# A change to a kernel

A Trainium2 kernel in raw Bass. Each change is traced through the code before it is run; then its result is given, and at the end why.

## The kernel

This version passes the check below. Parts that the changes do not touch are left out, as marked.

~~~python
from contextlib import ExitStack
import numpy as np
import concourse.bass as bass
from concourse import mybir
from concourse.alu_op_type import AluOpType as ALU
ACT = mybir.ActivationFunctionType
F32 = mybir.dt.float32
F32R = mybir.dt.float32r
I32 = mybir.dt.int32
AX = mybir.AxisListType
P = 128
B, T, D = 4, 1024, 128
TB = T // P
NT = B * TB
G4 = 4
EPS = 1e-5
E0, H0 = 8, 512
CAP = int(B * T / E0 * 1.25)
ST = CAP // P
NSLOT = E0 * CAP
NH, DH = 16, 64
HD = NH * DH
HG = 4
NG = NH // HG
E1, MR = 16, 32
NS, MS = 2, 64
MB = E1 * MR // P
# ... lines 28 to 42 left out
class Sync:
    def __init__(self, nc, ctx):
        self.nc = nc
        mk = lambda n, e: Engine(n, e, ctx.enter_context(nc.semaphore(f"done_{n}")))
# ... lines 47 to 51 left out
    def mark(self, name, e):
        self.marks[name] = (e, self.turn, e.k, e.base if isinstance(e.base, int) else None)
# ... lines 54 to 67 left out
    def need(self, waiter, *names, apart=False):
        latest = {}
        for name in names:
            if name in self.marks:
                e, v = self.value(name)
                latest[e.name] = max(latest.get(e.name, (e, v)), (e, v), key=lambda x: x[1])
        waits = []
        for e, v in latest.values():
            key = (id(waiter), e.name)
            turn, done = self.waited.get(key, (-1, (0, 0)))
            if turn == self.turn and done >= v:
                continue
            self.waited[key] = (self.turn, v)
            waits.append((e.sem, e.base + v[1] if v[0] else v[1]))
        if apart and any(not isinstance(value, int) for _, value in waits):
            waits = [(sem, value if isinstance(value, int) else waiter.to_reg(value)) for sem, value in waits]
            waiter.wait_ge(next(e.sem for e in self.all if e.eng is waiter), 1)
        for sem, value in waits:
            waiter.wait_ge(sem, value)
    def need_apart(self, waiter, *names):
        self.need(waiter, *names, apart=True)
    def loop(self, first, last, body):
        def counted(n):
            self.turn += 1
            before = [e.k for e in self.all]
            body(n)
            return [e.k - b for e, b in zip(self.all, before)]
        for e in self.all:
            e.base += e.k
            e.k = 0
        got = counted(first)
        for e, g in zip(self.all, got):
            e.per = g
        start = [e.base + g for e, g in zip(self.all, got)]
        with self.nc.Fori(first + 1, last) as n:
            for e, s in zip(self.all, start):
                e.base, e.k = n * e.per + (s - (first + 1) * e.per), 0
            again = counted(n)
            assert again == got, (got, again)
        for e, s in zip(self.all, start):
            e.base, e.k = s + (last - first - 1) * e.per, 0
        self.turn += 1
        for m, (e, turn, k, base) in list(self.marks.items()):
            if turn == self.turn - 1 and base is None:
                self.marks[m] = (e, turn, k - e.per, e.base)
# ... lines 113 to 115 left out
class Kernel:
    def __init__(self, nc, ctx, io):
        self.nc, self.ctx, self.io = nc, ctx, io
        self.mem, self.outer, self.scratch = ctx, [], {}
        self.s = Sync(nc, ctx)
        self.pe, self.act, self.dve, self.pool, self.sp = nc.tensor, nc.scalar, nc.vector, nc.gpsimd, nc.sync
        self.psum = ctx.enter_context(nc.psum_tensor("psum", [P, 8, 512], F32))
        self.bank = [self.psum[:, i, :] for i in range(8)]
        self.dma_sems, self.dma_total = {}, {}
    def sb(self, name, shape, dt=F32):
        return self.mem.enter_context(self.nc.sbuf_tensor(f"sb_{name}", shape, dt))
    def phase(self):
        self.outer.append(self.mem)
        self.mem = ExitStack()
        self.scratch = {}
    def end_phase(self):
        for waiter in (self.pe, self.act, self.dve, self.pool, self.sp):
# ... lines 133 to 137 left out
    def V(self, name, ins):
        self.s.did(name, self.s.dve, ins)
    def S(self, name, ins):
        self.s.did(name, self.s.act, ins)
    def M(self, name, ins):
        self.s.did(name, self.s.pe, ins)
    def GP(self, name, ins):
        self.s.did(name, self.s.pool, ins)
    def load(self, name, out, in_, queue=None):
        sem = self.ctx.enter_context(self.nc.semaphore(f"dma_{name}"))
        self.dma_sems[name] = sem
        self.dma_total[name] = 16
        (queue or self.sp).dma_start(out, in_).then_inc(sem, 16)
    def loaded(self, waiter, *names):
        for name in names:
            waiter.wait_ge(self.dma_sems[name], self.dma_total[name])
    def stats(self, tag, tiles, buf):
        v, need, V = self.dve, self.s.need, self.V
        st, mv, y, h, t, nm = buf
        n = len(tiles)
        for i, x in enumerate(tiles):
            ins = v.bn_stats(st[:, i, :], x)
        V(f"{tag}.st", ins)
        yield DVE, 0.2 * n
        self.s.need_apart(v, f"{tag}.st")
        for i in range(n):
            ins = v.bn_aggr(mv[:, i, :], st[:, i, :])
        V(f"{tag}.mv", ins)
        yield DVE, 0.07 * n
        need(v, f"{tag}.mv")
        V(f"{tag}.v", v.tensor_scalar(t[:, 0:n], mv[:, 0:n, 1], EPS, None, ALU.add))
        V(f"{tag}.h", v.tensor_scalar(h[:, 0:n], mv[:, 0:n, 1], EPS, -0.5, ALU.add, ALU.mult))
        yield DVE, 0.15
        need(v, f"{tag}.v")
        V(f"{tag}.y", v.tensor_scalar(y[:, 0:n].bitcast(I32), t[:, 0:n].bitcast(I32), -0.5, 1597463007.0,
                                      ALU.mult, ALU.add))
        yield DVE, 0.07
        for _ in range(3):
            need(v, f"{tag}.y")
            V(f"{tag}.t", v.tensor_tensor(t[:, 0:n], y[:, 0:n], y[:, 0:n], ALU.mult))
            yield DVE, 0.07
            need(v, f"{tag}.t")
            V(f"{tag}.t", v.tensor_tensor(t[:, 0:n], t[:, 0:n], h[:, 0:n], ALU.mult))
            yield DVE, 0.07
            need(v, f"{tag}.t")
            V(f"{tag}.y", v.scalar_tensor_tensor(y[:, 0:n], t[:, 0:n], 1.5, y[:, 0:n], ALU.add, ALU.mult))
            yield DVE, 0.07
        need(v, f"{tag}.y")
        V(f"{tag}.nm", v.scalar_tensor_tensor(nm[:, 0:n], mv[:, 0:n, 0], -1.0, y[:, 0:n], ALU.mult, ALU.mult))
        yield DVE, 0.07
    def normed(self, name, tag, outs, tiles, buf, *free):
        _, _, y, _, _, nm = buf
        self.s.need_apart(self.act, f"{tag}.nm", *free)
        for i, (out, x) in enumerate(zip(outs, tiles)):
            ins = self.act.activation(out, x, ACT.Identity, scale=y[:, i:i + 1], bias=nm[:, i:i + 1])
        self.S(name, ins)
    def stat_buffers(self, tag, n):
        return (self.sb(f"{tag}_st", [P, n, 6]), self.sb(f"{tag}_mv", [P, n, 2]), self.sb(f"{tag}_y", [P, n]),
                self.sb(f"{tag}_h", [P, n]), self.sb(f"{tag}_t", [P, n]), self.sb(f"{tag}_nm", [P, n]))
    def setup(self):
        nc, io, v, s, pe = self.nc, self.io, self.dve, self.s, self.pe
        need, V, S, M = s.need, self.V, self.S, self.M
        sb = self.sb
        self.X = sb("x", [P, NT, D])
        self.cols = sb("cols", [P, io["cols"].shape[1]])
        self.consts = sb("consts", [P, io["consts"].shape[1]])
        self.rowsb = sb("rows", [P, io["rows"].shape[1]])
        self.mT = [sb(f"mt{i}", [P, 6, B]) for i in range(2)]
# ... lines 206 to 213 stand in the diff
        self.H2 = sb("h2", [P, NT, D])
        self.LG = sb("lg", [P, NT, E0])
        self.l0_route_buffers()
        self.phase()
        self.wmod = sb("wmod", [P, 6 * D])
        self.W0 = sb("w0", [P, 4 * D])
        self.WoT = sb("wo0", [P, D])
        self.load("cols", self.cols[:], io["cols"])
        self.load("consts", self.consts[:], io["consts"])
        self.load("wmod0", self.wmod[:], io["wmod0"], self.act)
        for b in range(B):
            self.load(f"x{b}", self.X[:, b * TB:(b + 1) * TB, :],
                      io["x"][b].rearrange("(c p) d -> p c d", p=P), self.act if b % 2 else self.sp)
            if b == 0:
                self.load("rows", self.rowsb[:], io["rows"].to_broadcast([P, io["rows"].shape[1]]))
                self.load("w0", self.W0[:], io["w0"], self.act)
        self.load("wo0", self.WoT[:], io["wo0"])
        at = 0
        self.c = {}
        for name, w in CONSTS:
            self.c[name] = self.consts[:, at:at + w]
            at += w
        at = 0
        for name, w in COLS:
            self.c[name] = self.cols[:, at:at + w]
            at += w
        at = 0
        for name, w in ROWS:
            self.c[name] = self.rowsb[:, at:at + w]
            at += w
        self.zero = sb("zero", [P, 10 * D])
        self.GP("zero", self.pool.memset(self.zero[:], 0.0))
        self.disp = nc.dram_tensor("disp", [NSLOT, D], F32).ap()
        self.eout = nc.dram_tensor("eout", [NSLOT + 1, D], F32).ap()
        need(self.sp, "zero")
        sem = self.ctx.enter_context(nc.semaphore("dma_zeroed"))
# ... lines 250 to 255 left out
        self.sp.dma_start(self.eout[NSLOT:NSLOT + 1, :], self.zero[0:1, 0:D]).then_inc(sem, 16)
        self.loaded(self.act, "cols")
        S("sc", self.act.activation(self.sc[:], self.c["cT"].rearrange("p (l b) -> p l b", l=2), ACT.Silu))
    def modulations(self, lay):
        v, s, pe, act = self.dve, self.s, self.pe, self.act
        need, V, S, M = s.need, self.V, self.S, self.M
        w, mT, mB = self.wmod, self.mT[lay], self.mB[lay]
# ... lines 263 to 301 left out
    def rotation(self):
        v, s, pe, act = self.dve, self.s, self.pe, self.act
        need, V, S, M = s.need, self.V, self.S, self.M
# ... lines 305 to 341 left out
        for k in range(2):
            for half in range(2):
                bk = self.bank[5 + half]
# ... lines 345 to 353 left out
        sb = self.sb
        self.qT = sb("q_t", [P, NT * P])
        self.uT = sb("u_t", [P, NT * P])
        self.xn = sb("xn", [P, G4, D])
        self.hT = sb("h_t", [P, G4 * P])
# ... lines 359 to 374 left out
    def l0_stats(self, b):
        tiles = [self.X[:, b * TB + i, :] for i in range(TB)]
        at = slice(b * TB, (b + 1) * TB)
# ... lines 378 to 380 left out
    def l0_normed(self, b, half):
        n0 = b * TB + half * G4
        _, _, y, _, _, nm = self.stA
        self.s.need_apart(self.act, f"ln1.{b}", "l0.xT")
        for i in range(G4):
            ins = self.act.activation(self.xn[:, i, :], self.X[:, n0 + i, :], ACT.Identity,
                                      scale=y[:, bass.ds(n0 + i, 1)], bias=nm[:, bass.ds(n0 + i, 1)])
        self.S("l0.xn", ins)
    def l0_keys(self, b, half):
        v, s, pe, act, bank = self.dve, self.s, self.pe, self.act, self.bank
        need, V, S, M = s.need, self.V, self.S, self.M
        n0 = b * TB + half * G4
        sl = tokens(n0, G4)
# ... lines 394 to 401 left out
        S("l0.hT", act.activation(self.hT[:], bank[0], ACT.Identity, scale=at1(self.mT[0][:, 1, :], b),
                                  bias=at1(self.mT[0][:, 0, :], b)))
        yield ACTE, 0.7
        for j, bk in ((0, bank[3]), (1, bank[0])):
# ... lines 406 to 446 left out
        both = bank[5][:, 0:2 * D].rearrange("p (k d) -> p k d", k=2)
# ... lines 448 to 452 left out
        need, v = self.s.need, self.dve
# ... lines 454 to 456 left out
        need, v = self.s.need, self.dve
# ... lines 458 to 461 left out
    def l0_queries(self, b, half):
        v, s, pe, act, bank = self.dve, self.s, self.pe, self.act, self.bank
        need, V, S, M = s.need, self.V, self.S, self.M
        n0 = b * TB + half * G4
        sl = tokens(n0, G4)
# ... lines 467 to 482 left out
    def l0_output(self, b, half):
        v, s, pe, act, bank = self.dve, self.s, self.pe, self.act, self.bank
        need, V, S, M = s.need, self.V, self.S, self.M
        n0 = b * TB + half * G4
        sl = tokens(n0, G4)
# ... lines 488 to 510 left out
    def l0_moe_input(self, b, half):
        v, s, pe, act, bank = self.dve, self.s, self.pe, self.act, self.bank
        need, V, S, M = s.need, self.V, self.S, self.M
        n0 = b * TB + half * G4
        tiles = [self.X[:, n0 + i, :] for i in range(G4)]
# ... lines 516 to 558 left out
    def layer0_attention(self):
# ... lines 560 to 563 left out
        def body(b, first=False, last=False):
            if not first:
                before = [self.l0_output(b - 1, 1), self.l0_moe_input(b - 1, 0)]
            self.together(self.l0_queries(b, 0), *([] if first else before),
                          None if last else self.l0_keys(b + 1, 0),
                          self.l0_route(b - 2) if not isinstance(b, int) or b > 1 else None,
                          self.l0_stats(3) if first else None)
            self.l0_out_weights(b)
            self.together(self.l0_queries(b, 1), self.l0_output(b, 0),
                          None if first else self.l0_moe_input(b - 1, 1),
                          None if last else self.l0_keys(b + 1, 1))
            if not last:
                self.l0_close_state()
# ... lines 577 to 594 left out
        v, need, V = self.dve, self.s.need, self.V
# ... lines 596 to 626 left out
        sb = self.sb
        self.top = [sb(f"top{k}", [P, NT]) for k in range(2)]
        self.oh = [sb(f"oh{k}", [P, TB, E0]) for k in range(2)]
        self.label, self.seq, self.pre, self.rwk = (sb(f"rt_{x}", [P, TB, E0]) for x in ("label", "seq", "pre", "wk"))
# ... lines 631 to 634 left out
    def l0_route(self, b):
        v, s, pe, bank = self.dve, self.s, self.pe, self.bank
        need, V, M = s.need, self.V, self.M
# ... lines 638 to 646 left out
        flat = label[:].rearrange("p n e -> p (n e)")
        at, w = 2 * D, TB * E0
# ... lines 649 to 677 left out
        for k in range(2):
# ... lines 679 to 700 left out
            V(f"r0.slot{k}", v.tensor_copy(self.slot[k][:, bt], sf[:]))
            yield small
    def l0_dispatch(self, b):
        g = self.pool
        self.s.need(g, "r0.slot0", "r0.slot1", "l0.H2")
        if b == 0:
            self.loaded(g, "zeroed")
            self.dma_sems["dispatched"] = self.ctx.enter_context(self.nc.semaphore("dma_dispatched"))
            self.dma_total["dispatched"] = 2 * NT * 16
        for n in range(b * TB, (b + 1) * TB):
            for k in range(2):
                g.indirect_dma_start(out=self.disp, out_offset=bass.IndirectOffsetOnAxis(
                    ap=self.slot[k][:, n:n + 1], axis=0), in_=self.H2[:, n, :], in_offset=None,
                    bounds_check=NSLOT - 1, oob_is_err=False).then_inc(self.dma_sems["dispatched"], 16)
    def l0_weights(self):
        v, s, act = self.dve, self.s, self.act
        need, V, S = s.need, self.V, self.S
        V("r0.d", v.tensor_tensor(self.w0[1][:], self.top[1][:], self.top[0][:], ALU.subtract))
# ... lines 719 to 721 left out
        self.load("wmod1", self.wmod[:], self.io["wmod1"])
# ... lines 723 to 725 left out
        need(v, "r0.w")
        V("r0.w", v.reciprocal(self.w0[0][:], self.w0[0][:]))
        need(v, "r0.w")
        V("r0.w", v.tensor_tensor(self.w0[1][:], self.w0[1][:], self.w0[0][:], ALU.mult))
# ... lines 730 to 737 stand in the diff
        ws = sb("e_ws", [P, 2, 2, 2, H0], F32R)
        hs = sb("e_hs", [P, NB, CAP])
        sg = sb("e_sg", [P, CAP])
        y = sb("e_y", [P, ST, D])
        sem = lambda n: self.ctx.enter_context(nc.semaphore(n))
# ... lines 743 to 748 left out
        def load_weights(e, i):
            sp.dma_start(w12[:, i, 0, :], io["w1"][e]).then_inc(s_w[i], 16)
            sp.dma_start(w12[:, i, 1, :], io["w2"][e]).then_inc(s_w[i], 16)
        def load_w3(e, i):
            sp.dma_start(w3[:, i, :, :], io["w3"][e].rearrange("(m p) d -> p m d", p=P)).then_inc(s_w3[i], 16)
        def load_slots(e, i):
            sp.dma_start(xe[:, i, :, :], self.disp[bass.ds(e * CAP, CAP), :].rearrange("(a p) d -> p a d", p=P)
                         ).then_inc(s_x[i], 16)
        def split_weights(m, use, i):
            cols = slice(m * P, (m + 1) * P)
            act.wait_ge(s_w[i], use * 32)
            need(act, f"e.mm{i}")
            S("e.wh", act.copy(ws[:, i, 0, :, cols], w12[:, i, :, cols]))
            need(v, "e.wh")
            V(f"e.ws{i}", v.tensor_tensor(ws[:, i, 1, :, cols], w12[:, i, :, cols],
                                          ws[:, i, 0, :, cols].bitcast(F32), ALU.subtract))
        def turn_slots(use, i):
            pe.wait_ge(s_x[i], use * 16)
            need(pe, "e.xT")
            for a in range(ST):
                bk, col = (6, a) if a < 4 else (7, 0)
                ins = pe.transpose(bank[bk][:, col * P:(col + 1) * P], xe[:, i, a, :], self.c["ident"])
            M("e.tr", ins)
            s.mark(f"e.tr{i}", s.pe)
# ... lines 773 to 778 left out
        def product(out, w, i, m, cols):
            for k, (wp, xp) in enumerate(((0, 0), (0, 1), (1, 0))):
                ins = pe.matmul(out, ws[:, i, wp, w, m * P:(m + 1) * P], xT[:, i, xp, cols],
                                start=(k == 0), stop=(k == 2))
            return ins
# ... lines 784 to 792 left out
        def body(pair, last=False):
            for i in range(2):
# ... lines 795 to 800 left out
                for m in range(NB):
                    for half in range(2):
# ... lines 803 to 807 left out
                        S(f"e.sg{half}", act.activation(sg[:, cols], bank[2 * half][:, 0:HC], ACT.Silu))
                        need(v, f"e.sg{half}", f"e.mm{i}", "e.down")
                        V(f"e.h{half}", v.tensor_tensor(hs[:, m, cols], bank[2 * half + 1][:, 0:HC], sg[:, cols],
                                                        ALU.mult))
                    if more:
                        split_weights(m, pair + 1 + i, 1 - i)
                if more:
                    turn_slots(pair + 1 + i, 1 - i)
                need(pe, "e.h0", "e.h1")
                pe.wait_ge(s_w3[i], (pair + 1) * 16)
                for a in range(ST):
                    bk, col = (4, a) if a < 4 else (5, 0)
                    need(pe, f"e.y{min(a, 4) // 4}")
                    for m in range(NB):
                        ins = pe.matmul(bank[bk][:, col * P:(col + 1) * P], hs[:, m, a * P:(a + 1) * P],
                                        w3[:, i, m, :], start=(m == 0), stop=(m == NB - 1))
                M("e.down", ins)
                need(act, "e.down")
                if not isinstance(e, int) or e > 0:
                    act.wait_ge(s_y, e * 16)
                S("e.y0", act.copy(y[:, 0:4, :], bank[4].rearrange("p (a d) -> p a d", d=D)))
                S("e.y1", act.copy(y[:, 4, :], bank[5][:, 0:P]))
                if not last:
                    need(sp, "e.down")
                    load_w3(e + 2, i)
                need(sp, "e.y1")
                sp.dma_start(self.eout[bass.ds(e * CAP, CAP), :].rearrange("(a p) d -> p a d", p=P),
                             y[:]).then_inc(s_y, 16)
        s.loop(0, PAIRS - 1, body)
        body(PAIRS - 1, last=True)
        self.dma_sems["experts"], self.dma_total["experts"] = s_y, E0 * 16
        s.mark("experts", s.act)
        for e in (self.sp, self.act, self.dve, self.pe, self.pool):
            e.wait_ge(s_y, E0 * 16)
        self.end_phase()
# ... lines 843 to 848 stand in the diff
        self.Wo = sb("a_wo", [P, HD // P, D])
        self.csQ = sb("a_csq", [P, 2, T])
        self.G = [sb(f"a_g{k}", [P, NT, D]) for k in range(2)]
        self.state = sb("a_state", [P, NG, 2, 2, 2 * (DH + 1)])
        self.load("wq1", self.Wq[:], io["wq1"], self.act)
        self.load("wk1", self.Wk[:], io["wk1"])
        self.load("wv1", self.Wv[:], io["wv1"], self.act)
        self.load("wo1", self.Wo[:], io["wo1"].rearrange("(m p) d -> p m d", p=P))
        self.load("csq", self.csQ[:].rearrange("p k t -> p (k t)"), io["csq"].to_broadcast([P, 2 * T]), self.act)
# ... lines 858 to 873 stand in the diff
        self.Kb = each("kb", [P, HG, DH])
        self.Kr = each("kr", [P, 2, HG, DH])
        self.Va = each("va", [P, HG, DH + 1])
        self.KT = each("kt", [P, 2, P])
        self.Sm = each("sm", [P, 2, 2, P], 2)
        self.den = sb("a_den", [P, HG])
# ... lines 880 to 889 stand in the diff
        self.V("a.init", v.memset(self.state[:], 0.0))
    def a_mix(self, n):
        v, s = self.dve, self.s
        need, V = s.need, self.V
        x, b = self.X[:, n, :], n // TB
        v.wait_ge(self.gathered, n + 1)
        V("a.m", v.tensor_scalar(self.mt1[:], self.G[0][:, n, :], self.w0[0][:, bass.ds(n, 1)], None, ALU.mult))
        yield
        need(v, "a.m")
        V("a.m", v.scalar_tensor_tensor(self.mt1[:], self.G[1][:, n, :], self.w0[1][:, bass.ds(n, 1)], self.mt1[:],
                                        ALU.mult, ALU.add))
        yield
        need(v, "a.m")
        V("a.m", v.tensor_tensor(self.mt1[:], self.mt1[:], self.mB[0][:, b, 5, :], ALU.mult))
        yield
# ... lines 905 to 944 stand in the diff
        w = HG * DH
        need(pe, "a.hT", "a.Qp", "a.KTc")
        for j in range(2):
            ins = pe.matmul(bank[0][:, j * P:(j + 1) * P], self.Wq[:, (2 * g + j) * P:(2 * g + j + 1) * P],
                            self.hT1[:], start=True, stop=True)
        M("a.qmm", ins)
        need(pe, "a.Va")
        pe.matmul(bank[1][:, 0:w], self.hT1[:], self.Wk[:, g * w:(g + 1) * w], start=True, stop=True)
        M("a.kvmm", pe.matmul(bank[1][:, w:2 * w], self.hT1[:], self.Wv[:, g * w:(g + 1) * w],
                              start=True, stop=True))
        need(v, "a.kvmm", f"a.Kr{g}", f"a.KT{g}")
        V("a.Kb", v.tensor_tensor(self.Kb[g][:].rearrange("p h d -> p (h d)"), bank[1][:, 0:w],
                                  self.c["bk1"][:, g * w:(g + 1) * w], ALU.add))
        s.mark(f"a.Kb{g}", s.dve)
# ... lines 959 to 961 left out
        s.mark(f"a.Va{g}", s.dve)
        need(act, "a.qmm", f"a.Qr{g}", f"a.S{g}")
        for j in range(2):
            ins = act.activation(self.Qp[g][:, j, :], bank[0][:, j * P:(j + 1) * P], ACT.Relu,
                                 bias=self.c["bq1"][:, 2 * g + j:2 * g + j + 1])
        S("a.Qp", ins)
        s.mark(f"a.Qp{g}", s.act)
        s.need_apart(act, "a.Kb", f"a.U{g}")
        for k in range(2):
            ins = act.activation(self.Kr[g][:, k, :, :], self.Kb[g][:], ACT.Relu,
                                 scale=self.c[("cos1", "sin1")[k]][:, bass.ds(n, 1)])
        S(f"a.Kr{g}", ins)
    def a_queries(self, n, g):
        v, need = self.dve, self.s.need
        c = n % TB
        need(v, f"a.Qp{g}", f"a.I{g}")
        self.V(f"a.Qr{g}", v.tensor_tensor(self.Qr[g][:], self.Qp[g][:].unsqueeze(1).to_broadcast([P, 2, 2, P]),
                                           self.csQ[:, :, tokens(c, 1)].unsqueeze(2).to_broadcast([P, 2, 2, P]),
# ... lines 980 to 982 left out
        need = self.s.need
# ... lines 984 to 993 left out
        v, s, pe, bank, i = self.dve, self.s, self.pe, self.bank, g % 2
        need = s.need
# ... lines 996 to 1008 left out
        pe, bank, need = self.pe, self.bank, self.s.need
# ... lines 1010 to 1018 left out
    def a_values(self, n, g):
        v, s, pe, bank, i = self.dve, self.s, self.pe, self.bank, g % 2
        need, V, M = s.need, self.V, self.M
        need(pe, f"a.Sm{i}", f"a.Qr{g}", "a.On", "a.state", "a.init")
        w = 2 * (DH + 1)
        for j in range(2):
            pair = bank[4][:, j * w:(j + 1) * w]
            for k in range(2):
                pe.matmul(pair, self.Qr[g][:, k, j, :],
# ... lines 1028 to 1036 left out
        for half in range(2):
            p = slice(half * DH, (half + 1) * DH)
            cols = slice(half * (DH + 1), (half + 1) * (DH + 1))
            st = self.state[p, g, :, :, cols].rearrange("p k j d -> p (k j) d")
            u = self.psum[p, 5:7, :].rearrange("p k (j x) -> p (k j) x", j=2)[:, :, cols]
            ins = v.scalar_tensor_tensor(st, st, self.c["keep"][p, bass.ds(n, 1)], u, ALU.mult, ALU.add)
# ... lines 1043 to 1045 left out
                V("a.den", v.reciprocal(self.den[:], self.den[:]))
        V("a.state", ins)
        need(v, "a.den", f"a.oT{g}")
        V("a.On", v.tensor_tensor(self.O[:, HG * g:HG * (g + 1), :], o4[:, :, 0:DH],
                                  self.den[:].unsqueeze(2).to_broadcast([P, HG, DH]), ALU.mult))
# ... lines 1051 to 1057 stand in the diff
                               self.O[:, 2 * blk:2 * blk + 2, :].rearrange("p h d -> p (h d)"), self.c["ident"])
        self.M(f"a.oT{g}", ins)
        need(act, f"a.oT{g}", "a.Y")
        self.S("a.oTc", act.copy(self.oT1[:, 2 * g:2 * g + 2, :],
                                 self.bank[7][:, 0:2 * P].rearrange("p (j t) -> p j t", j=2)))
# ... lines 1063 to 1069 stand in the diff
        M("a.Y", ins)
        need(v, "a.Y")
        V("a.Yread", v.tensor_tensor(self.yt1[:], bank[7][:, 0:D], self.c["bo1"], ALU.add))
        need(v, "a.Yread")
        V("a.y", v.tensor_tensor(self.yt1[:], self.yt1[:], self.mB[1][:, n // TB, 2, :], ALU.mult))
# ... lines 1075 to 1081 stand in the diff
            for _ in range(count):
                next(pre, None) if pre else None
        if known(2):
            self.a_project(*at(2))
        steps(3)
        if known(0):
            self.a_scores(g)
        if known(1):
            self.a_keys_turned(at(1)[1])
            self.a_queries(*at(1))
# ... lines 1092 to 1102 stand in the diff
        if known(-2):
            self.a_turned(at(-2)[1])
    def l1_attention(self):
        s = self.s
        self.l1_attention_setup()
# ... lines 1108 to 1191 stand in the diff
        oh = [sb(f"m_oh{k}", [P, NT, E1]) for k in range(2)]
        top = [sb(f"m_top{k}", [P, NT]) for k in range(2)]
        z, w1, w2 = (sb(f"m_{x}", [P, NT]) for x in ("z", "w1", "w2"))
# ... lines 1195 to 1201 stand in the diff
        V("m.d2", v.tensor_tensor(w2[:], top[1][:], top[0][:], ALU.subtract))
        need(act, "m.d2")
        act.activation(dl[:], dl[:], ACT.Exp)
        S("m.exp", act.activation(w2[:], w2[:], ACT.Exp))
        need(v, "m.exp")
        V("m.z", v.tensor_reduce(z[:], dl[:], AX.X, ALU.add))
# ... lines 1208 to 1216 left out
        for k, w in enumerate((w1, w2)):
            V(f"m.oh{k}", v.tensor_tensor(oh[k][:], oh[k][:], w[:].unsqueeze(2).to_broadcast([P, NT, E1]), ALU.mult))
        need(v, "m.oh1")
        V("m.cm", v.tensor_tensor(cm[:], oh[0][:], oh[1][:], ALU.add))
        need(v, "m.cm")
        V("m.hi", v.tensor_copy(self.comb[:, :, 0, :], cm[:]))
        need(v, "m.hi")
# ... lines 1224 to 1230 stand in the diff
                                   self.comb[:, q * G4 + i, :, :].rearrange("p k e -> p (k e)").bitcast(F32),
                                   self.c["ident"])
# ... lines 1233 to 1271 stand in the diff
        V("m.x", v.tensor_tensor(x, x, self.yo[:], ALU.add))
        need(self.sp, "m.x")
        self.sp.dma_start(self.io["out"].rearrange("b (c p) d -> p (b c) d", p=P)[:, bass.ds(n0, G4), :],
                          x).then_inc(self.stored, 16)
    def build(self):
# ... lines 1277 to 1282 left out
        self.l1_moe()
def build(nc, io):
    with ExitStack() as ctx:
        Kernel(nc, ctx, io).build()
def at1(ap, b):
    return ap[:, bass.ds(b, 1)]
def tokens(n0, count):
    return bass.ds(n0 * P, count * P)
CONSTS = [("ident", P), ("headmask", P), ("upto", P), ("ones", P), ("pos", TB), ("iota8", E0), ("iota16", E1),
          ("cos1", NT), ("sin1", NT), ("keep", NT), ("cosmask", P), ("quarter", 1)]
COLS = [("cT", 2 * B), ("bq", 1), ("bu", 1), ("lnw", 1), ("lnb", 1), ("bq1", NH // 2)]
ROWS = [("theta", D), ("bkv", 2 * D), ("bout", D), ("bg", E0), ("bk1", HD), ("bv1", HD), ("bo1", D)]
def layout(i):
    f = {k: np.asarray(a) for k, a in i.items()}
# ... lines 1297 to 1299 left out
    consts = np.concatenate([
        np.eye(P), (j[:, None] // 8 == j[None, :] // 8), (j[:, None] <= j[None, :]), np.ones((P, P)),
        j[:, None] + P * np.arange(TB)[None, :],
        np.broadcast_to(np.arange(E0)[None, :], (P, E0)), np.broadcast_to(np.arange(E1)[None, :], (P, E1)),
        np.tile(cs.reshape(TB, P).T, (1, B)), np.tile(sn.reshape(TB, P).T, (1, B)),
        np.broadcast_to((np.arange(NT) % TB != 0)[None, :], (P, NT)),
        np.where(j[:, None] <= j[None, :], np.cos(np.pi / (2.0 * T) * (j[None, :] - j[:, None])), 0.0),
        np.full((P, 1), np.pi / 2),
    ], axis=1).astype(np.float32)
# ... lines 1309 to 1312 left out
    ], axis=1)
# ... lines 1314 to 1329 left out
def kernel(**inputs):
# ... lines 1331 to 1333 left out
    arrays, io = {}, {}
    for name, a in layout(inputs).items():
        arrays[f"in_{name}"] = np.ascontiguousarray(a)
        io[name] = nc.dram_tensor(f"in_{name}", a.shape, mybir.dt.from_np(a.dtype), kind="ExternalInput").ap()
    io["out"] = nc.dram_tensor("out", (B, T, D), F32, kind="ExternalOutput").ap()
# ... lines 1339 to 1341 left out
~~~

## The check

Each version is built for the chip and then run in the instruction-level simulator with its race detector on. The run must end, and the outputs must be finite and agree with the reference within bounds. A version can fail by a data race, a semaphore race, a deadlock, NaN or inf, wrong values, a read of memory that it has not written, or a refusal by the build. The simulator fills memory that was never written with NaN and refuses most reads of bytes that still belong to an earlier tile. The race detector takes semaphore waits and drains, with what follows from them, as order. Queue order serves between TensorE's matmuls and transposes, except in the row-tile case below; on another engine it does not order a compute instruction's write after an earlier compute instruction's read, whatever the distance. It also counts as data races, when nothing orders them, two engines on one PSUM bank and 32-partition quadrant, reads included; two matmuls from different row tiles of one tiling mode into one bank and quadrant; and two Pool instructions in which different Q7 cores both read or both write the same 16 partitions, the cores being counted from each operand's start partition. A wait on an engine's compute instruction covers its earlier compute instructions. Most reads of SBUF or PSUM bytes last written under another tensor's name are refused, padding included.

## Change 1, to the kernel above

~~~diff
--- before.py
+++ after.py
@@ -206,8 +206,6 @@
         self.mB = [sb(f"mb{i}", [P, B, 6, D]) for i in range(2)]
         self.w0 = [sb(f"w0_{k}", [P, NT]) for k in range(2)]
         self.slot = [sb(f"slot{k}", [P, NT], I32) for k in range(2)]
-        self.e_w12 = sb("e_w12", [P, 2, 2, H0])
-        self.e_w3 = sb("e_w3", [P, 2, H0 // P, D])
         self.phase()
         self.sc = sb("sc", [P, 2, B])
         self.scB = sb("scb", [P, B, P])
@@ -730,8 +728,9 @@
     def l0_experts(self):
         nc, v, s, pe, act, bank, sp = self.nc, self.dve, self.s, self.pe, self.act, self.bank, self.sp
         need, V, S, M, sb, io = s.need, self.V, self.S, self.M, self.sb, self.io
-        w12, w3 = self.e_w12, self.e_w3
         self.phase()
+        w12 = sb("e_w12", [P, 2, 2, H0])
+        w3 = sb("e_w3", [P, 2, H0 // P, D])
         NB = H0 // P
         xe = sb("e_x", [P, 2, ST, D])
         xT = sb("e_xt", [P, 2, 2, CAP], F32R)
@@ -843,6 +842,8 @@
     def l1_attention_setup(self):
         sb, io, g = self.sb, self.io, self.pool
         self.phase()
+        self.l1_moe_setup()
+        self.phase()
         self.Wq = sb("a_wq", [P, HD])
         self.Wk = sb("a_wk", [P, HD])
         self.Wv = sb("a_wv", [P, HD])
@@ -858,16 +859,16 @@
         ring = [self.ctx.enter_context(self.nc.semaphore(f"dma_gather{k}")) for k in range(4)]
         self.gathered = self.ctx.enter_context(self.nc.semaphore("gathered_tiles"))
         self.loaded(g, "experts")
-        for n in range(NT + len(ring)):
-            done = n - len(ring)
-            if done >= 0:
+        done = 0
+        for n in range(NT):
+            for k in range(2):
+                g.indirect_dma_start(out=self.G[k][:, n, :], out_offset=None, in_=self.eout,
+                                     in_offset=bass.IndirectOffsetOnAxis(ap=self.slot[k][:, n:n + 1], axis=0)
+                                     ).then_inc(ring[n % len(ring)], 16)
+            while done < (n if n < 3 else NT if n == NT - 1 else n + 2 - len(ring)):
                 g.wait_ge(ring[done % len(ring)], 32 * (done // len(ring) + 1))
                 g.sem_inc(self.gathered, 1)
-            if n < NT:
-                for k in range(2):
-                    g.indirect_dma_start(out=self.G[k][:, n, :], out_offset=None, in_=self.eout,
-                                         in_offset=bass.IndirectOffsetOnAxis(ap=self.slot[k][:, n:n + 1], axis=0)
-                                         ).then_inc(ring[n % len(ring)], 16)
+                done += 1
         each = lambda name, shape, count=NG: [sb(f"a_{name}{i}", shape) for i in range(count)]
         self.Qp = each("qp", [P, 2, P])
         self.Qr = each("qr", [P, 2, 2, P])
@@ -880,10 +881,11 @@
         self.O = sb("a_o", [P, NH, DH])
         self.oT1 = sb("a_ot", [P, HD // P, P])
         self.hT1 = sb("a_ht", [P, P])
-        self.xn1 = sb("a_xn", [P, D])
+        self.xn1 = sb("a_xn", [P, 2, D])
+        self.h3 = sb("a_h3", [P, P])
         self.mt1 = sb("a_mt", [P, D])
         self.yt1 = sb("a_yt", [P, D])
-        self.st1 = self.stat_buffers("s1", 1)
+        self.st1 = self.stat_buffers("s1", 2)
         v = self.dve
         for va in self.Va:
             v.memset(va[:], 1.0)
@@ -905,40 +907,70 @@
         need(v, "a.m")
         V("a.m", v.tensor_tensor(x, x, self.mt1[:], ALU.add))
         s.mark("a.mixed", s.dve)
-    def a_pre(self, n):
+    def a_norms(self, tiles):
         v, s = self.dve, self.s
         need, V = s.need, self.V
-        x = self.X[:, n, :]
         st, mv, y, h, t, _ = self.st1
-        s.need_apart(v, "a.mixed")
-        V("a.st", v.bn_stats(st[:, 0, :], x))
+        at = slice(min(tiles), max(tiles) + 1)
+        s.need_apart(v, "a.mixed", "a.x")
+        for i, n in tiles.items():
+            ins = v.bn_stats(st[:, i, :], self.X[:, n, :])
+        V("a.st", ins)
         yield
         s.need_apart(v, "a.st")
-        V("a.mv", v.bn_aggr(mv[:, 0, :], st[:, 0, :]))
+        for i in tiles:
+            ins = v.bn_aggr(mv[:, i, :], st[:, i, :])
+        V("a.mv", ins)
         yield
         need(v, "a.mv")
-        V("a.v", v.tensor_scalar(t[:], mv[:, :, 1], EPS, None, ALU.add))
-        V("a.hh", v.tensor_scalar(h[:], mv[:, :, 1], EPS, -0.5, ALU.add, ALU.mult))
+        V("a.v", v.tensor_scalar(t[:, at], mv[:, at, 1], EPS, None, ALU.add))
+        V("a.hh", v.tensor_scalar(h[:, at], mv[:, at, 1], EPS, -0.5, ALU.add, ALU.mult))
         yield
         need(v, "a.v")
-        V("a.y0", v.tensor_scalar(y[:].bitcast(I32), t[:].bitcast(I32), -0.5, 1597463007.0, ALU.mult, ALU.add))
+        V("a.y0", v.tensor_scalar(y[:, at].bitcast(I32), t[:, at].bitcast(I32), -0.5, 1597463007.0,
+                                  ALU.mult, ALU.add))
         yield
         for _ in range(3):
             need(v, "a.y0", "a.hh")
-            V("a.t", v.scalar_tensor_tensor(t[:], y[:], h[:], y[:], ALU.mult, ALU.mult))
+            V("a.t", v.tensor_tensor(t[:, at], y[:, at], y[:, at], ALU.mult))
             yield
             need(v, "a.t")
-            V("a.y0", v.scalar_tensor_tensor(y[:], t[:], 1.5, y[:], ALU.add, ALU.mult))
+            V("a.t", v.tensor_tensor(t[:, at], t[:, at], h[:, at], ALU.mult))
+            yield
+            need(v, "a.t")
+            V("a.y0", v.scalar_tensor_tensor(y[:, at], t[:, at], 1.5, y[:, at], ALU.add, ALU.mult))
             yield
         need(v, "a.y0", "a.xT")
-        V("a.xn", v.tensor_scalar(self.xn1[:], x, mv[:, 0, 0:1], y[:], ALU.subtract, ALU.mult))
-    def a_ready(self, n):
-        pe, act, b = self.pe, self.act, n // TB
-        self.s.need(pe, "a.xn", "a.Yread", "a.oTc")
-        self.M("a.xT", pe.transpose(self.bank[7][:, 0:P], self.xn1[:], self.c["ident"]))
-        self.s.need_apart(act, "a.xT", "a.kvmm")
-        self.S("a.hT", act.activation(self.hT1[:], self.bank[7][:, 0:P], ACT.Identity,
-                                      scale=at1(self.mT[1][:, 1, :], b), bias=at1(self.mT[1][:, 0, :], b)))
+        for i, n in tiles.items():
+            ins = v.tensor_scalar(self.xn1[:, i, :], self.X[:, n, :], mv[:, i, 0:1], y[:, i:i + 1],
+                                  ALU.subtract, ALU.mult)
+        V("a.xn", ins)
+    BANK7 = ("a.Yread", "a.oTc", "a.hT", "a.h3", "a.lg")
+    def a_ready(self, tiles):
+        pe, act, s = self.pe, self.act, self.s
+        s.need(pe, "a.xn", *self.BANK7)
+        for i in tiles:
+            ins = pe.transpose(self.bank[7][:, i * P:(i + 1) * P], self.xn1[:, i, :], self.c["ident"])
+        self.M("a.xT", ins)
+        if 0 in tiles:
+            b = tiles[0] // TB
+            s.need_apart(act, "a.xT", "a.kvmm")
+            self.S("a.hT", act.activation(self.hT1[:], self.bank[7][:, 0:P], ACT.Identity,
+                                          scale=at1(self.mT[1][:, 1, :], b), bias=at1(self.mT[1][:, 0, :], b)))
+        if 1 in tiles:
+            n = tiles[1]
+            b = n // TB
+            s.need_apart(act, "a.xT", "a.lgmm")
+            for out in (self.h3[:], self.h3T[:, tokens(n, 1)]):
+                ins = act.activation(out, self.bank[7][:, P:2 * P], ACT.Identity,
+                                     scale=at1(self.mT[1][:, 4, :], b), bias=at1(self.mT[1][:, 3, :], b))
+            self.S("a.h3", ins)
+    def a_logits(self, n):
+        pe, v, need = self.pe, self.dve, self.s.need
+        need(pe, *self.BANK7)
+        self.M("a.lgmm", pe.matmul(self.bank[7][:, 2 * P:2 * P + E1], self.h3[:], self.Wr[:], start=True, stop=True))
+        need(v, "a.lgmm")
+        self.V("a.lg", v.tensor_copy(self.lg1[:, n, :], self.bank[7][:, 2 * P:2 * P + E1]))
     def a_project(self, n, g):
         v, s, pe, act, bank = self.dve, self.s, self.pe, self.act, self.bank
         need, V, S, M = s.need, self.V, self.S, self.M
@@ -1051,7 +1083,7 @@
         s.mark(f"a.On{g}", s.dve)
     def a_turned(self, g):
         pe, act, need = self.pe, self.act, self.s.need
-        need(pe, f"a.On{g}", "a.oTc", "a.hT", "a.Yread")
+        need(pe, f"a.On{g}", *self.BANK7)
         for j in range(2):
             blk = 2 * g + j
             ins = pe.transpose(self.bank[7][:, j * P:(j + 1) * P],
@@ -1063,7 +1095,7 @@
     def a_output(self, n):
         v, s, pe, bank = self.dve, self.s, self.pe, self.bank
         need, V, M = s.need, self.V, self.M
-        need(pe, "a.oTc", "a.hT", "a.Yread")
+        need(pe, *self.BANK7)
         for m in range(HD // P):
             ins = pe.matmul(bank[7][:, 0:D], self.oT1[:, m, :], self.Wo[:, m, :], start=(m == 0),
                             stop=(m == HD // P - 1))
@@ -1075,7 +1107,7 @@
         need(v, "a.y")
         x = self.X[:, n, :]
         V("a.x", v.tensor_tensor(x, x, self.yt1[:], ALU.add))
-    def a_step(self, n, g, pre=None, first=0, last=NT * NG):
+    def a_step(self, n, g, pre=None, first=0, last=NT * NG, norms=None):
         at = lambda d: (n + (g + d) // NG, (g + d) % NG)
         known = lambda d: first <= g + d < last
         def steps(count):
@@ -1092,11 +1124,13 @@
         steps(5)
         if known(-1):
             self.a_update(at(-1)[1])
+        if g == 2 and norms and 1 in norms:
+            self.a_logits(norms[1])
         if g == 2 and known(-3):
             self.a_output(n - 1)
-        if g == 1 and pre:
-            steps(20)
-            self.a_ready(n + 1)
+        if g == 1 and norms:
+            steps(30)
+            self.a_ready(norms)
         if known(-1):
             self.a_values(*at(-1))
         steps(3)
@@ -1108,84 +1142,85 @@
         self.loaded(self.pe, "wq1", "wk1", "wv1", "wo1")
         self.loaded(self.dve, "csq")
         s.need(self.act, "mod1")
-        def body(n, first=-NG, last=3 * NG):
-            pre = self.a_pre(n + 1) if last > NG else None
+        def body(n, first=-2 * NG, last=3 * NG):
+            norms = {}
+            if last > NG:
+                norms[0] = n + 1
+            if first < -NG:
+                norms[1] = n - 2
+            chain = self.a_norms(norms)
             mix = self.a_mix(n + 2) if last > 2 * NG else None
             for g in range(NG):
-                self.a_step(n, g, (pre, pre, None, mix)[g], first, last)
-        for _ in self.a_mix(0):
-            pass
-        for _ in self.a_pre(0):
-            pass
-        self.a_ready(0)
-        for _ in self.a_mix(1):
-            pass
+                self.a_step(n, g, (chain, chain, None, mix)[g], first, last, norms)
+        def run(stream):
+            for _ in stream:
+                pass
+        run(self.a_mix(0))
+        run(self.a_norms({0: 0}))
+        self.a_ready({0: 0})
+        run(self.a_mix(1))
         self.a_step(0, -2)
         self.a_step(0, -1)
         body(0, first=0)
-        s.loop(1, NT - 2, body)
+        body(1, first=-NG)
+        s.loop(2, NT - 2, body)
         body(NT - 2, last=2 * NG)
         body(NT - 1, last=NG)
         self.a_step(NT - 1, NG, first=0, last=NG)
         self.a_step(NT - 1, NG + 1, first=0, last=NG)
         self.a_output(NT - 1)
+        for n in (NT - 2, NT - 1):
+            run(self.a_norms({1: n}))
+            self.a_ready({1: n})
+            self.a_logits(n)
         self.end_phase()
-    def l1_moe(self):
-        s = self.s
+    def l1_moe_setup(self):
         io, sb = self.io, self.sb
-        self.phase()
         self.Wgu = sb("m_wgu", [P, 2, (MB + 1) * P])
+        self.Wgus = sb("m_wgus", [P, 2, 2, (MB + 1) * P], F32R)
         self.Wd = sb("m_wd", [P, MB + 1, D])
         self.Wr = sb("m_wr", [P, E1])
-        self.load("wgu", self.Wgu[:], io["wgu"], self.act)
         self.load("wr", self.Wr[:], io["wr"])
+        self.load("wgu", self.Wgu[:], io["wgu"])
         self.load("wd", self.Wd[:], io["wd"].rearrange("(m p) d -> p m d", p=P))
         self.ex_in = sb("m_ex0", [2 * E1, MB * P])
-        self.load("expand", self.ex_in[:], io["expand"], self.act)
-        self.ex = sb("m_ex", [2 * E1, MB * P], F32R)
+        self.load("expand", self.ex_in[:], io["expand"])
         self.h3T = sb("m_h3t", [P, NT * P])
         self.lg1 = sb("m_lg", [P, NT, E1])
-        self.xn3 = sb("m_xn", [P, G4, D])
-        self.hl3 = sb("m_hl", [P, G4, P])
-        self.st3 = self.stat_buffers("s3", G4)
-        self.sg3 = [sb(f"m_sg{k}", [P, G4 * P]) for k in range(2)]
-        self.hd3 = [sb(f"m_hd{k}", [P, G4 * P]) for k in range(MB + 1)]
+    def l1_moe(self):
+        s, sb = self.s, self.sb
+        self.ex = sb("m_ex", [2 * E1, MB * P], F32R)
+        each = lambda name, shape, dt=F32: [sb(f"m_{name}{i}", shape, dt) for i in range(2)]
+        self.sg3 = each("sg", [P, G4 * P])
+        self.hs3 = each("hs", [P, 2, G4 * P], F32R)
+        self.hd3 = each("hd", [P, MB + 1, G4 * P])
         self.comb = sb("m_comb", [P, NT, 2, E1], F32R)
         self.combT = sb("m_combt", [2 * E1, NT * P], F32R)
         self.yo = sb("m_yo", [P, G4, D])
-        self.loaded(self.pe, "wr", "wgu", "wd")
-        s.loop(0, NT // G4, self.m_logits)
+        self.stored = self.ctx.enter_context(self.nc.semaphore("dma_stored"))
+        self.loaded(self.act, "wgu")
+        for w in range(2):
+            self.S("m.wh", self.act.copy(self.Wgus[:, 0, w, :], self.Wgu[:, w, :]))
+        self.m_split(0, 0)
         self.m_routing()
-        self.stored = self.ctx.enter_context(self.nc.semaphore("dma_stored"))
-        s.loop(0, NT // G4, self.m_experts)
-        self.sp.wait_ge(self.stored, NT // G4 * 16)
+        s.need(self.dve, "m.wh")
+        for w in range(2):
+            self.V("m.ws", self.dve.tensor_tensor(self.Wgus[:, 1, w, :], self.Wgu[:, w, :],
+                                                  self.Wgus[:, 0, w, :].bitcast(F32), ALU.subtract))
+        self.loaded(self.pe, "wd")
+        groups = NT // G4
+        def body(pair, last=False):
+            for i in (1, 0):
+                gi = 2 * pair + (1 if i else 2)
+                if last and i == 0:
+                    self.m_down(gi - 1, 1)
+                else:
+                    self.m_experts(gi, i, gi - 1, gi + 1 if not last else None)
+        self.m_experts(0, 0, None, 1)
+        s.loop(0, groups // 2 - 1, body)
+        body(groups // 2 - 1, last=True)
+        self.sp.wait_ge(self.stored, groups * 16)
         self.end_phase()
-    def m_logits(self, gi):
-        v, s, pe, act, bank = self.dve, self.s, self.pe, self.act, self.bank
-        need, V, S, M = s.need, self.V, self.S, self.M
-        b, n0 = gi // (TB // G4), gi * G4
-        tiles = [self.X[:, n0 + i, :] for i in range(G4)]
-        for _ in self.stats("ln5", tiles, self.st3):
-            pass
-        self.normed("m.xn", "ln5", [self.xn3[:, i, :] for i in range(G4)], tiles, self.st3, "m.xT")
-        need(pe, "m.xn", "m.hT")
-        for i in range(G4):
-            ins = pe.transpose(bank[0][:, i * P:(i + 1) * P], self.xn3[:, i, :], self.c["ident"])
-        M("m.xT", ins)
-        self.s.need_apart(act, "m.xT", "m.lgmm")
-        flat = self.hl3[:].rearrange("p n t -> p (n t)")
-        S("m.hT", act.activation(flat, bank[0][:, :], ACT.Identity, scale=at1(self.mT[1][:, 4, :], b),
-                                 bias=at1(self.mT[1][:, 3, :], b)))
-        need(self.pool, "m.hT")
-        self.GP("m.h3", self.pool.tensor_copy(self.h3T[:, tokens(n0, G4)], flat))
-        need(pe, "m.hT", "m.lg")
-        for i in range(G4):
-            ins = pe.matmul(bank[1][:, i * E1:(i + 1) * E1], self.hl3[:, i, :], self.Wr[:], start=True, stop=True)
-        M("m.lgmm", ins)
-        need(v, "m.lgmm")
-        V("m.lg", v.tensor_copy(self.lg1[:, bass.ds(n0, G4), :],
-                                bank[1][:, 0:G4 * E1].rearrange("p (n e) -> p n e", e=E1)))
-        need(act, "m.h3")
     def m_routing(self):
         v, s, pe, act, bank = self.dve, self.s, self.pe, self.act, self.bank
         need, V, S, M, sb = s.need, self.V, self.S, self.M, self.sb
@@ -1195,7 +1230,7 @@
         dl, cm = sb("m_dl", [P, NT, E1]), sb("m_cm", [P, NT, E1])
         self.loaded(v, "expand")
         V("m.ex", v.tensor_copy(self.ex[:], self.ex_in[:]))
-        need(v, "m.lg")
+        need(v, "a.lg")
         for _ in self.top2("t1", self.lg1[:], [o[:] for o in oh], NT, E1, self.c["iota16"], [t[:] for t in top]):
             pass
         V("m.dl", v.tensor_tensor(dl[:], self.lg1[:], top[0][:].unsqueeze(2).to_broadcast([P, NT, E1]), ALU.subtract))
@@ -1224,7 +1259,7 @@
         V("m.lo", v.tensor_tensor(self.comb[:, :, 1, :], cm[:], self.comb[:, :, 0, :].bitcast(F32), ALU.subtract))
         need(pe, "m.lo")
         for q in range(NT // G4):
-            bk = bank[2 + q % 2]
+            bk = bank[4 + q % 2]
             need(pe, f"m.ct{q % 2}")
             for i in range(G4):
                 ins = pe.transpose(bk[0:2 * E1, i * P:(i + 1) * P],
@@ -1233,39 +1268,59 @@
             M("m.ctT", ins)
             need(act, "m.ctT")
             S(f"m.ct{q % 2}", act.copy(self.combT[:, q * G4 * P:(q + 1) * G4 * P], bk[0:2 * E1, :]))
-    def m_experts(self, gi):
+    def m_split(self, gi, i):
+        v, s, act = self.dve, self.s, self.act
+        sl = tokens(gi * G4, G4)
+        s.need(act, f"m.gu{i}")
+        self.S("m.hh", act.copy(self.hs3[i][:, 0, :], self.h3T[:, sl]))
+        s.need(v, "m.hh")
+        self.V(f"m.hl{i}", v.tensor_tensor(self.hs3[i][:, 1, :], self.h3T[:, sl],
+                                           self.hs3[i][:, 0, :].bitcast(F32), ALU.subtract))
+    def m_experts(self, gi, i, before, after):
         v, s, pe, act, bank = self.dve, self.s, self.pe, self.act, self.bank
         need, V, S, M = s.need, self.V, self.S, self.M
+        sl = tokens(gi * G4, G4)
+        hs = self.hs3[i]
+        def product(out, w, blk):
+            for k, (wp, xp) in enumerate(((0, 0), (0, 1), (1, 0))):
+                ins = pe.matmul(out, self.Wgus[:, wp, w, blk * P:(blk + 1) * P], hs[:, xp, :],
+                                start=(k == 0), stop=(k == 2))
+            return ins
+        for j, blk in enumerate([MB] + list(range(MB))):
+            k = j % 2
+            need(pe, f"m.hl{i}", "m.ws", f"m.h{k}")
+            M("m.gate", product(bank[2 * k], 0, blk))
+            M(f"m.gu{i}", product(bank[2 * k + 1], 1, blk))
+            s.mark("m.up", s.pe)
+            if blk < MB:
+                s.need_apart(pe, f"m.hc{k}", "m.ct0", "m.ct1", "m.ex")
+                M("m.ce", pe.matmul(bank[4 + k], self.ex[:, blk * P:(blk + 1) * P], self.combT[:, sl],
+                                    start=True, stop=True))
+            need(act, "m.gate", f"m.h{k}")
+            S(f"m.sg{k}", act.activation(self.sg3[k][:], bank[2 * k], ACT.Silu))
+            hd = self.hd3[i][:, blk, :]
+            need(v, f"m.sg{k}", "m.up", f"m.down{i}")
+            V(f"m.h{k}", v.tensor_tensor(hd, bank[2 * k + 1], self.sg3[k][:], ALU.mult))
+            if blk < MB:
+                need(v, f"m.h{k}", "m.ce")
+                V(f"m.hc{k}", v.tensor_tensor(hd, bank[4 + k], hd, ALU.mult))
+                s.mark(f"m.hd{i}", s.dve)
+            if j == 1 and before is not None:
+                self.m_down(before, 1 - i)
+            if j == 2 and after is not None:
+                self.m_split(after, 1 - i)
+    def m_down(self, gi, i):
+        v, s, pe, bank = self.dve, self.s, self.pe, self.bank
+        need, V, M = s.need, self.V, self.M
         b, n0 = gi // (TB // G4), gi * G4
-        sl = tokens(n0, G4)
-        need(pe, "m.h3", "m.ct0", "m.ct1", "m.ex")
-        order = [MB] + list(range(MB))
-        for j, blk in enumerate(order):
-            i = j % 2
-            need(pe, f"m.h{i}")
-            pe.matmul(bank[2 * i][:, :], self.Wgu[:, 0, blk * P:(blk + 1) * P], self.h3T[:, sl], start=True, stop=True)
-            M(f"m.gu{i}", pe.matmul(bank[2 * i + 1][:, :], self.Wgu[:, 1, blk * P:(blk + 1) * P], self.h3T[:, sl],
-                                    start=True, stop=True))
-            if blk < MB:
-                self.s.need_apart(pe, f"m.hc{i}")
-                M(f"m.ce{i}", pe.matmul(bank[4 + i][:, :], self.ex[:, blk * P:(blk + 1) * P], self.combT[:, sl],
-                                        start=True, stop=True))
-            need(act, f"m.gu{i}", f"m.h{i}")
-            S(f"m.sg{i}", act.activation(self.sg3[i][:], bank[2 * i][:, :], ACT.Silu))
-            hd = self.hd3[blk]
-            need(v, f"m.sg{i}", "m.down")
-            V(f"m.h{i}", v.tensor_tensor(hd[:], bank[2 * i + 1][:, :], self.sg3[i][:], ALU.mult))
-            if blk < MB:
-                need(v, f"m.h{i}", f"m.ce{i}")
-                V(f"m.hc{i}", v.tensor_tensor(hd[:], bank[4 + i][:, :], hd[:], ALU.mult))
-        need(pe, "m.hc0", "m.hc1", "m.y")
-        for i in range(G4):
-            for j, blk in enumerate(order):
-                ins = pe.matmul(bank[6][:, i * P:(i + 1) * P], self.hd3[blk][:, i * P:(i + 1) * P], self.Wd[:, blk, :],
-                                start=(j == 0), stop=(j == MB))
-        M("m.down", ins)
-        need(v, "m.down", "m.x")
-        V("m.y", v.tensor_tensor(self.yo[:], bank[6][:, :].rearrange("p (n d) -> p n d", d=D),
+        need(pe, f"m.hd{i}", "m.y")
+        for t in range(G4):
+            for blk in range(MB + 1):
+                ins = pe.matmul(bank[6][:, t * P:(t + 1) * P], self.hd3[i][:, blk, t * P:(t + 1) * P],
+                                self.Wd[:, blk, :], start=(blk == 0), stop=(blk == MB))
+        M(f"m.down{i}", ins)
+        need(v, f"m.down{i}", "m.x")
+        V("m.y", v.tensor_tensor(self.yo[:], bank[6].rearrange("p (n d) -> p n d", d=D),
                                  rows(self.mB[1][:, b, 5, :], G4), ALU.mult))
         need(v, "m.y")
         x = self.X[:, bass.ds(n0, G4), :]
~~~

### Trace

1. Hunks in order.
- `setup`: `e_w12`, `e_w3` leave the long-lived memory. `l0_experts`: the same two are allocated inside its phase.
- `l1_attention_setup`: `phase(); self.l1_moe_setup(); phase()`, so MoE weights, `h3T` and `lg1` sit in an outer phase.
- The gather loop on Pool is reordered over `ring`, four semaphores, and `gathered`.
- `xn1` becomes [P,2,D], `h3` is new, `st1` has two slots.
- `a_pre` becomes `a_norms(tiles)`; `a_ready(tiles)` uses bank 7 columns 0..255; `a_logits` uses bank 7 columns 256..271; `BANK7` is a wait list.
- `a_turned`, `a_output`, `a_step` take the new waits and calls.
- `l1_attention`: bodies for 0 and 1 peeled, loop 2..NT-2, tail norms.
- `l1_moe`: `Wgus`, `hs3`, `hd3` pairs, three-pass F32R products, pair loop, banks 0-6.
- `m_routing`: waits `a.lg`, transposes to banks 4, 5.

2. Moved expert weights. Who reads or loads `e_w12` before `l0_experts`? Printed loads are `load_weights(e, i)` inside `l0_experts`, after the new allocation. Lines 743 to 748 are left out. Any early prefetch by `self.e_w12` elsewhere would be an attribute error; none is printed. New tenants reuse bytes freed by an earlier phase, whose `end_phase` makes all five engines wait. `l0_dispatch` DMAs read `H2` and `slot`, both long-lived. The zeroing DMAs read `self.zero`, and Pool waits on `zeroed` before dispatch.

3. Phase nesting. `phase()` pushes `mem`, and sets `mem` to a new stack and `scratch` to empty. `l1_attention_setup` calls it twice; `l1_attention` ends one, `l1_moe` ends the other, having dropped its own `phase()`. The pushes balance. `l1_moe` allocates `m_ex` and the rest after the attention phase closed, onto the outer stack: stack order holds. Does `end_phase` reset `scratch`? Left out (133-137). `top2` may cache scratch tiles; the MoE uses tag "t1", and attention shows no `top2`. Layer 0's route scratch was cleared by the phases between.

4. Bytes per partition of the outer phase: Wgu 2·640·4 = 5120, as (MB+1)·P = 5·128; Wgus 10240; Wd 2560; Wr 64; ex0 2048; h3T 16384; lg1 2048: 38464. Attention: Wq, Wk, Wv, Wo 16384; csQ 8192; G 32768; state NG·4·130·4 = 8320; Qp 4·1024; Qr 4·2048; Kb 4·1024; Kr 4·2048; Va 4·1040; KT 4·1024; Sm 2·2048; O 4096; oT1 4096; small tiles about 4.5 KB: about 115 KB. Long-lived: X 16384, H2 16384, mB 2·12288, rows (128+256+128+8+1024+1024+128)·4 = 10784, consts about 2.9 KB, the rest 2-3 KB: about 73 KB plus route buffers of about 2 KB. Total about 229 KB of about 208 KiB? Summed again: 38464; 16384+8192+32768+8320 = 65664; 4096+8192+4096+8192+4160+4096+4096 = 36928; 8192 for O and oT1; small: hT1 512, xn1 1024, h3 512, mt1 512, yt1 512, den and st1 about 110: 3200. Attention is 113984. Long-lived: 16384+16384+24576+10784+2900+1200+512+w0, slot 512 = 73252, plus oh, label and the like 6·256, top 256: about 75100. Sum: 227548 bytes.

5. That exceeds about 208 KiB, so each size needs a check. Is `rowsb` or `H2` on the inner stack? `H2`, printed at 214, comes after the `self.phase()` in the diff's context (`self.slot…`, `self.phase()`, `self.sc`, `self.scB`) and before a second `self.phase()`. So `H2`, `LG` and the route buffers belong to an intermediate phase, which ends somewhere unseen, plausibly before layer 1. Without 16384+512+1800 the long-lived part is about 56400. The total becomes 38464 + 113984 + 56400 = 208848, against about 208 KiB: about 4 KiB of slack, to be added in bytes. The exact bytes. Long-lived: 16384 + cols 80 + consts 3076 + rows 10784 + mT 192 + mB 24576 + w0 and slot 512 = 55604. Outer phase: 38464. Attention: 16384+8192+32768+8320+36928+16+8192+512+1024+512+512+512+96 = 113968. The sum is 208036, under about 212,800 by about 4,800 bytes. That rests on the `H2` phase being closed, which lines 843 and earlier do not show; the printed nesting allows it.

7. Gather loop, by hand. n=0: issue on ring[0], no wait. n=1: bound 1, wait ring[0] ≥ 32, `gathered` 1. n=2: bound 2, wait ring[1]. n=3: bound 1, none. n=4: issue on ring[0], whose tile 0 is already waited. n=5: ring[1] reused after tile 1, then tile 2 waited. n=6: ring[2] reused after tile 2. n=31: bound 32, done=28..31, ring[0] ≥ 32·8 = 256. Never two tiles in flight on one ring semaphore, and `gathered` ends at 32, so a wait for `n + 1` is always met.

8. The norms chain. `bn_aggr` rewrites `mv`, which the earlier `a.xn` read; it waits on `a.st`, issued after that `a.xn` on DVE, and that covers it. X of tile n-2 gets `a.x` in body n-1 at g=2, and `need_apart(v, "a.mixed", "a.x")` precedes the read. `xn1` is rewritten only after `a.xT`.

9. Bank 7. Its writers (`a_ready`, `a_logits`, `a_turned`, `a_output`) all wait on `BANK7`, which names the readers `a.Yread`, `a.oTc`, `a.hT`, `a.h3`, `a.lg`. At g=2, `a_logits` is followed by `a_output`, whose wait includes `a.lg`. `h3` is rewritten after `a.lgmm`. No two engines meet there.

10. `a_logits` operands: `self.h3[:]` and `self.Wr[:]`. `h3` is awaited through `a.h3` in BANK7. Who writes `Wr`, and who waits? `self.load("wr", self.Wr[:], io["wr"])` on SP raises `dma_wr` by 16. The removed `l1_moe` line was `self.loaded(self.pe, "wr", "wgu", "wd")`. Its replacements are `self.loaded(self.act, "wgu")` and `self.loaded(self.pe, "wd")`; `m_routing` keeps `self.loaded(v, "expand")`. None names "wr". `l1_attention` has `self.loaded(self.pe, "wq1", "wk1", "wv1", "wo1")`, unchanged, and the whole of that function is printed.

11. Does another wait cover it? "wk1" and "wo1" are issued on SP after "wr", and PE waits on both. The Trainium skill's DMA page states that completion is not FIFO per issuing engine and that only a DMA's own full increment means its data has landed. So these waits prove that `wr` was issued, not that it was written. Gather waits use other semaphores; DVE and ACT waits lead back only to their own loads. The left-out lines of `a_step`'s helpers have no reason to name `wr`, and none is printed. The first read is `a_logits(0)` in the body for n=2: long after the load in time, so values are likely right, yet nothing orders the DMA's write with PE's read.

12. The remaining MoE code. `Wgus` high copies wait "wgu"; `m.ws` waits `m.wh`; PE waits `m.ws`, `m.hl{i}`. `h3T` was written by ACT before `end_phase`. Banks 4, 5: `m.ce` waits `m.ct0`, `m.ct1`, `m.hc{k}`. Bank 6 waits `m.y`. `hd3[i]` is rewritten after `m.down{i}`. The pair loop covers groups 1..7 after group 0, with the last down for group 7. All closed.

13. Weighing: space is tight but adds up, and the gather, norms, bank 7 and MoE chains close. The lost wait on `dma_wr` stays open: SP's DMA write of `m_wr` against the `a.lgmm` matmul. The forecast is a data race, flagged whatever the timing; the doubt is whether the detector takes the later same-queue loads as order.

Verdict before the run: it fails with a data race (chance of passing: 20 in 100).

### Result

The version passed the check.

## Why change 1 passed

A near version failed with a data race:

~~~text
PsumBankConflict: PSUM bank conflict (core 0): Activation READ(psum) and the earlier PE WRITE(psum) both use PSUM bank 2, partitions 0-31, and nothing orders them: the earlier instruction is PE instruction #4437 and engine Activation is only synchronized with PE instructions through #4424.
Prior Instruction I-6267 :  PE Matmult out=[dt.float32@psum_set+1024:[[4096, 128], [1, 512]]] in=[dt.float32r@sb_m_hs0_set:[[1024, 128], [1, 512]], dt.float32r@sb_m_wgus_set+1280:[[2560, 128], [1, 128]]] start_tensor_calc=False stop_tensor_calc=True tile_size=(128, 128) tile_position=(0, 0)  update:S[done_pe]++1
[cut]
~~~

From that version to this one:

~~~diff
--- before.py
+++ after.py
@@ -1260,5 +1260,5 @@
         need(pe, "m.lo")
         for q in range(NT // G4):
-            bk = bank[2 + q % 2]
+            bk = bank[4 + q % 2]
             need(pe, f"m.ct{q % 2}")
             for i in range(G4):
~~~

The easiest break is at the join of `m_routing` and the first `m_experts`. The combine-weight transposes and the expert products share PSUM, and TensorE runs ahead of ScalarE. Products write `bank[2 * k]` and `bank[2 * k + 1]`, banks 0 to 3, after waiting only on `m.hl{i}`, `m.ws` and `m.h{k}`. The wait on `"m.ct0", "m.ct1"` stands later, in front of `m.ce`.

With `bk = bank[4 + q % 2]`, the first other writer of banks 4 and 5 is `m.ce`, which has that wait.

The near version had `bank[2 + q % 2]`. Its blamed matmul writes offset 1024, which is bank 2, from `sb_m_wgus_set+1280`: the third pass of the gate for block 0. The reader is likely the `m.ct0` copy for q=6. Four transposes for q=7, six matmuls for block MB (its gate and up products, three passes each) and three gate passes for block 0 make 13, and 4424 + 13 = 4437. The message and the Trainium skill's PSUM page give the rule: two engines on one bank and quadrant need order.

`Wr` likely holds through the SP loads issued after it, whose semaphores TensorE awaits.

The trace in hindsight. Step 11 went wrong: "So these waits prove that `wr` was issued, not that it was written." It took "completion is not FIFO" as general. The Trainium skill's DMA page says the increment is a strongly ordered write that lands after every earlier write from that SDMA engine; its counterexample is a later DMA on fewer engines.

`self.load("wr", self.Wr[:], io["wr"])` precedes "wk1" and "wo1" on SP. All three have 128-partition SBUF tiles, so each likely runs on 16 engines (the DRAM shape of `io["wr"]` is not printed). TensorE's full count on "wk1" then implies that `wr` landed. The run raised no race, as that predicts; this alone settles nothing about the chip.

Step 12 quoted the bank 4 and 5 waits correctly, but never compared them with banks 0 to 3, which have no `m.ct` wait.

Step 4's 227548 counted `H2` as still live; step 5 corrected it to 208036.

To carry over. When a shared wait moves later in a block, check that every PSUM bank an earlier stage still reads is first rewritten after it. When a DMA's own wait is lost, compare its engines with those of a later awaited DMA of the same queue before calling it unordered.
